# A change to a kernel

A Trainium2 kernel in raw Bass. Each change is traced through the code before it is run; then its result is given, and at the end why.

## The inputs

From the reference program:

~~~python
kernel_name = 'mk_gnn_preln_d4_gnn_r32_fa12d4'
~~~

The reference program's inputs, by name, type and shape:

~~~text
x: float32 [3125, 128]
src: int32 [100000]
dst: int32 [100000]
edge_attr_64: float32 [100000, 64]
edge_type_4: int32 [100000]
edge_weight: float32 [100000]
edge_weight1: float32 [100000, 1]
node_vec1: float32 [3125, 1]
L1_gnn_W: float32 [128, 128]
L1_gnn_att_src: float32 [8, 16]
L1_gnn_att_dst: float32 [8, 16]
L1_gnn_bias: float32 [128]
L2_gnn_W1: float32 [4, 128, 128]
L2_gnn_b1: float32 [128]
L2_gnn_W2: float32 [4, 128, 128]
L2_gnn_b2: float32 [128]
L2_gnn_W3: float32 [4, 128, 128]
L2_gnn_b3: float32 [128]
L3_gnn_Wq: float32 [128, 128]
L3_gnn_bq: float32 [128]
L3_gnn_Wk: float32 [128, 128]
L3_gnn_bk: float32 [128]
L3_gnn_Wv: float32 [128, 128]
L3_gnn_bv: float32 [128]
L3_gnn_We: float32 [64, 8]
L3_gnn_be: float32 [8]
L3_gnn_Wc1: float32 [1, 32]
L3_gnn_bc1: float32 [32]
L3_gnn_Wc2: float32 [32, 8]
L3_gnn_bc2: float32 [8]
L3_gnn_Wd1: float32 [1, 16]
L3_gnn_bd1: float32 [16]
L3_gnn_Wd2: float32 [16, 8]
L3_gnn_bd2: float32 [8]
L3_gnn_Wo: float32 [128, 128]
L3_gnn_bo: float32 [128]
L3_gnn_gamma: float32 [128]
L3_gnn_beta: float32 [128]
~~~

## The kernel

This version passes the check below. Parts that the changes do not touch are left out, as marked.

~~~python
import concourse.bass as bass
from concourse import mybir
from contextlib import ExitStack
F32 = mybir.dt.float32
I32 = mybir.dt.int32
BF16 = mybir.dt.bfloat16
ALU = mybir.AluOpType
ACT = mybir.ActivationFunctionType
AXX = mybir.AxisListType.X
P = 128
N = 3125
D = 128
W = -(-N // P)
NP = W * P
# ... lines 15 to 40 left out
S = sum(CAPS)
# ... lines 42 to 49 left out
class Chain:
    def __init__(self, engine, sem):
        self.engine, self.sem, self.n = engine, sem, 0
    def __call__(self, instruction):
        instruction.then_inc(self.sem, 1)
        self.n += 1
        self.engine.wait_ge(self.sem, self.n)
# ... lines 57 to 82 left out
def in_one_block(k, *stages):
    with k.nc.Block() as block:
        engines = {"sync": block.sync, "gpsimd": block.gpsimd, "vector": block.vector,
                   "scalar": block.scalar, "tensor": block.tensor}
        for name in engines:
            bodies = [stage[name] for stage in stages if name in stage]
            if bodies:
                @engines[name]
                def _(engine):
                    for body in bodies:
                        body(engine)
# ... lines 94 to 99 left out
def norm_steps(k, ctx, tag, src, dst, relu=True, loads=(), late=(), ahead=None, beside=None):
# ... lines 101 to 108 left out
    def vector(v):
# ... lines 110 to 120 left out
        if beside is not None:
            v.wait_ge(s_ld, 16 * len(loads))
            beside(v, step)
# ... lines 124 to 434 left out
def sort_by_dst(k, io, edges, unsorted):
# ... lines 436 to 442 left out
    with ExitStack() as ctx:
# ... lines 444 to 454 left out
        s_own, s_v, s_pos, s_list, s_back, s_kept, s_st, s_fin, s_z, s_w1 = (
            k.sem(f"sort_{name}") for name in ("own_made", "v", "places_made", "listed", "read_back", "kept",
                                               "stored", "reloaded", "dist_cleared", "dist_loaded"))
# ... lines 458 to 462 left out
        def if_unsorted(body):
            def run(engine):
                needed = engine.value_load(unsorted[0:1, 0:1], min_val=0, max_val=E)
                with engine.If(needed):
                    body(engine)
                with engine.Else():
                    engine.nop()
                engine.nop(nofuse=True)
# ... lines 471 to 540 left out
                         "gpsimd": if_unsorted(gpsimd), "sync": if_unsorted(sync)})
def attr_terms(k, io, ctx, unsorted, space):
    A = 64
    PAIRS = 4
    CHUNKS = 7
    GROUPS = EC // (2 * PAIRS * CHUNKS)
    per = 2 * PAIRS * CHUNKS
    chunks = GROUPS * CHUNKS
    attr = space[:, 0:2 * per * A].rearrange("p (q e a) -> p q e a", q=2, a=A)
    attr_t = k.sb(ctx, "attr_t", [P, 2, PAIRS, P])
    we2 = k.sb(ctx, "we_twice", [P, 2, HEADS])
    be = k.sb(ctx, "be_row", [1, per, HEADS])
    kept = k.sb(ctx, "attr_kept", [P, 2, per, HEADS])
    s_z, s_w = k.sem("attr_cleared"), k.sem("attr_weights_loaded")
    s_at = [k.sem(f"attr_loaded{q}") for q in range(2)]
    s_tr, s_cp, s_mm, s_ev = (k.sem(f"attr_{name}") for name in ("transposed", "copied", "terms_done", "terms_kept"))
    s_st = [k.sem(f"attr_terms_stored{q}") for q in range(2)]
    rest = E - (P - 1) * EC
    linear = k.nc.dram_tensor("attr_terms_by_edge", [P * EC, HEADS], F32).ap()
    view = linear.rearrange("(p e) r -> p e r", e=EC)
    turn_in = space[:, 0:TILE_COLS * HEADS].rearrange("p (c e h) -> p c e h", e=P, h=HEADS)
    turn_out = k.sb(ctx, "attr_turned", [P, 2, HEADS, P])
    whole, more = EC // P * P, EC - EC // P * P
    C7 = TILE_COLS // P
    s_back, s_turn, s_tkept = (k.sem(f"attr_{name}") for name in ("terms_read", "terms_turned", "turns_kept"))
    s_tst = [k.sem(f"attr_turns_stored{q}") for q in range(2)]
    def gpsimd(pool):
        pool.memset(we2[:, :, :], 0.0).then_inc(s_z, 1)
        pool.wait_ge(s_z, 1)
        pool.memset(attr[96:P, :, :, :], 0.0).then_inc(s_z, 1)
        pool.wait_ge(s_z, 2)
    def transposes(pe, c):
        g, n = divmod(c, CHUNKS)
        if n == 0:
            parts = sum(3 if h * per < rest else 2 for h in range(g % 2, g + 1, 2))
            pe.wait_ge(s_at[g % 2], 16 * parts)
        if c >= 2:
            pe.wait_ge(s_cp, c - 1)
        for a in range(PAIRS):
            e = n * 2 * PAIRS + 2 * a
            ins = pe.transpose(k.ps[c % 2][:, a * P:(a + 1) * P],
                               attr[:, g % 2, e:e + 2, :].rearrange("p a b -> p (a b)"), k.ident[:, :])
        ins.then_inc(s_tr, 1)
    def products(pe, c):
        g, n = divmod(c, CHUNKS)
        if n == 0:
            if g >= 2:
                pe.wait_ge(s_ev, g - 1)
            pe.matmul(k.ps[2 + g % 2][:, 0:per * HEADS], k.ones[0:1, :], be[:, :, :].rearrange("p e h -> p (e h)"),
                      start=True, stop=False)
        pe.wait_ge(s_cp, c + 1)
        for a in range(PAIRS):
            col = (n * PAIRS + a) * 2 * HEADS
            ins = pe.matmul(k.ps[2 + g % 2][:, col:col + 2 * HEADS], attr_t[:, c % 2, a, :],
                            we2[:, :, :].rearrange("p a b -> p (a b)"), start=False,
                            stop=n == CHUNKS - 1 and a == PAIRS - 1)
        ins.then_inc(s_mm, 1)
    def tensor(pe, first, last):
        if first == 0:
            pe.wait_ge(s_w, 48)
            transposes(pe, 0)
        for c in range(first, last):
            if c + 1 < chunks:
                transposes(pe, c + 1)
            products(pe, c)
    def scalar(act):
        for c in range(chunks):
            g, n = divmod(c, CHUNKS)
            act.wait_ge(s_tr, c + 1)
            if c >= 2:
                act.wait_ge(s_mm, c - 1)
            act.copy(attr_t[:, c % 2, :, :], k.ps[c % 2][:, :].rearrange("p (a b) -> p a b", b=P)).then_inc(s_cp, 1)
# ... lines 613 to 619 stand in the diff
            rows = P if c < EC // P else more
            for j in range(2):
                n = c * 2 + j
                if n >= 2:
                    pe.wait_ge(s_tkept, n - 1)
                for h in range(4):
                    ins = pe.transpose(k.ps[n % 2][:, h * P:h * P + rows], turn_in[0:rows, c, :, j * 4 + h],
                                       k.ident[0:rows, 0:rows])
                ins.then_inc(s_turn, 1)
    def keep_turns(act):
        for c in range(C7):
            rows = P if c < EC // P else more
            if c >= 2:
                act.wait_ge(s_tst[c % 2], 16 * (c // 2))
            for j in range(2):
                n = c * 2 + j
# ... lines 636 to 652 stand in the diff
            act.wait_ge(s_st[g % 2], 16 * (g // 2))
        act.copy(kept[:, g % 2, :, :], k.ps[2 + g % 2][:, 0:per * HEADS].rearrange("p (e h) -> p e h", h=HEADS))\
            .then_inc(s_ev, 1)
    def load(sp, table, g):
        q, e = g % 2, g * per
        if g >= 2:
            sp.wait_ge(s_tr, (g - 1) * CHUNKS)
        whole = table[0:(P - 1) * EC, :].rearrange("(p e) a -> p e a", e=EC)
        sp.dma_start(attr[0:112, q, :, :], whole[0:112, e:e + per, :]).then_inc(s_at[q], 16)
        sp.dma_start(attr[112:P - 1, q, :, :], whole[112:P - 1, e:e + per, :]).then_inc(s_at[q], 16)
        n = min(per, rest - e)
        if n > 0:
            at = (P - 1) * EC + e
            sp.dma_start(attr[P - 1:P, q, 0:n, :], table[at:at + n, :].rearrange("(p e) a -> p e a", p=1))\
                .then_inc(s_at[q], 16)
    def store(sp, g):
        sp.wait_ge(s_ev, g + 1)
        sp.dma_start(view[:, g * per:(g + 1) * per, :], kept[:, g % 2, :, :]).then_inc(s_st[g % 2], 16)
    def sync(sp):
        sp.wait_ge(s_z, 2)
        sp.dma_start(we2[0:A, 0, :], io["L3_gnn_We"]).then_inc(s_w, 16)
        sp.dma_start(we2[A:2 * A, 1, :], io["L3_gnn_We"]).then_inc(s_w, 16)
        with k.nc.allow_non_contiguous_dma(reason="one short row, once"):
            sp.dma_start(be[:, :, :], io["L3_gnn_be"].rearrange("(a b h) -> a b h", a=1, b=1)
                         .to_broadcast([1, per, HEADS])).then_inc(s_w, 16)
        needed = sp.value_load(unsorted[0:1, 0:1], min_val=0, max_val=E)
        def both(table):
            for g in range(GROUPS):
                load(sp, table, g)
                if g >= 2:
                    store(sp, g - 2)
            for g in range(GROUPS - 2, GROUPS):
                store(sp, g)
        with sp.If(needed):
            both(k.sorted_attr)
        with sp.Else():
            both(io["edge_attr_64"])
# ... lines 690 to 697 stand in the diff
PER_WINDOW = P // J
AJ = W * J
BATCH = 8
HALVES = 2
TURN = BATCH * HALVES
VISITS = -(-(TE + BLOCKS + W * (TURN - 1)) // P) * P
TO_KEY = 32
class BlockCounts:
    CHUNKS = [(n, min(PSUM_BANK, VISITS - n)) for n in range(0, VISITS, PSUM_BANK)]
    PREP, DEG_WINDOWS, DEG_PARTS = (4, 5, 6, 7), 3, 5
    def __init__(self, k, const, rows):
        self.k, self.rows = k, rows
        f16 = mybir.dt.float16
        C7 = TILE_COLS // P
        self.at_aj = k.sb(const, "block_iota", [P, W, J], f16)
        self.visit_no = k.sb(const, "visit_iota", [P, VISITS], f16)
        self.tile_at = k.sb(const, "tile_numbers", [P, C7])
        self.vals = k.sb(const, "tile_values", [P, 4, TILE_COLS], BF16)
        self.up = k.sb(const, "tiles_up", [P, 2, P], BF16)
        self.down = k.sb(const, "degrees_down", [P, 2, P])
        self.one16 = k.sb(const, "one_row", [1, P], BF16)
        self.last_f = k.sb(const, "tile_last", [P, C7])
        self.near_d = k.sb(const, "degree_iota", [P, self.DEG_PARTS * P], f16)
        self.level = k.sb(const, "level_starts", [P, 3])
        self.deg_level = k.sb(const, "degree_levels", [P, W])
        self.key = k.sb(const, "visit_key", [P, VISITS])
        self.low_src = k.sb(const, "visit_low_src", [P, VISITS], BF16)
        self.table = k.sb(const, "visit_banks", [1, VISITS // BATCH], I32)
        self.group_i = k.sb(const, "window_groups", [1, W + 1], I32)
        self.iota16 = k.sb(const, "count_iota", [P, P], BF16)
        self.zero = k.sb(const, "count_zero", [1, PSUM_BANK], BF16)
        self.full = k.sb(const, "full_tiles", [P, 2, 3])
        self.pick = k.sb(const, "first_tile_pick", [P, W + 1])
        with ExitStack() as prep:
            self.junk = k.sb(prep, "count_junk", [P, PSUM_BANK])
            self.win = k.sb(prep, "window_visits", [P, 4, W])
            self.win_i = k.sb(prep, "window_visits_i", [P, W], I32)
            self.col = k.sb(prep, "block_columns", [P, 2, 3])
            self.sel = k.sb(prep, "block_select", [P, W])
            self.first_of = k.sb(prep, "block_first_of_window", [P, 2])
            self.jump = k.sb(prep, "block_jumps", [P, 2, P], BF16)
            self.minus = k.sb(prep, "block_minus", [P, 2, P], BF16)
            self.place = k.sb(prep, "block_bank", [P, 2, P], BF16)
            self.past = k.sb(prep, "block_past", [P, 2, VISITS], BF16)
            self.tile = k.sb(prep, "visit_tile", [P, VISITS], f16)
            self.sel_tile = k.sb(prep, "visit_select", [P, C7, VISITS], BF16)
            self.vals_i = k.sb(prep, "tile_values_i", [P, TILE_COLS], I32)
            self.bank_f = k.sb(prep, "visit_bank", [1, VISITS])
            self.packed = k.sb(prep, "visit_packed_banks", [1, VISITS // BATCH])
        with ExitStack() as late:
            self.step_h = k.sb(late, "tile_steps_high", [P, C7, P], BF16)
            self.step_l = k.sb(late, "tile_steps_low", [P, C7, P + 1], BF16)
            self.last_b = k.sb(late, "tile_last_batch", [P, 2, C7])
            self.over = k.sb(late, "tiles_behind", [P, 2, C7, self.DEG_PARTS * P], BF16)
            self.inside = k.sb(late, "degree_inside", [P, W])
            self.upto = k.sb(late, "edges_up_to", [P, W])
            self.deg_junk = k.sb(late, "degree_junk", [P, PSUM_BANK])
        ring = ExitStack()
        self.hot_aj = k.sb(ring, "hot_block", [P, HALVES, BATCH, AJ], BF16)
        self.hot_s = k.sb(ring, "hot_low_src", [P, HALVES, BATCH, P], BF16)
        self.crow = k.sb(ring, "count_rows", [P, 2, W, P])
        ring.close()
        (self.s_io, self.s_cv, self.s_full, self.s_fsum, self.s_off, self.s_bank, self.s_sel, self.s_out, self.s_taken,
         self.s_up, self.s_steps, self.s_over, self.s_deg, self.s_in, self.s_upto, self.s_shift, self.s_hot, self.s_used,
         self.s_sum, self.s_row, self.s_z, self.s_dv) = (
            k.sem(f"count_{name}") for name in
            ("iotas", "v", "full_counted", "full_spread", "jumps_made", "past_made", "visits_selected", "prepared",
             "prepared_taken", "tiles_up", "steps_made", "behind_made", "degrees_summed", "degrees_inside", "upto_made",
             "degrees_shifted", "hot", "used", "window_summed", "row_copied", "zero_set", "degree_steps"))
        self.s_st = [k.sem(f"count_stored{q}") for q in range(2)]
        self.outs = [(what, c) for what in ("off", "key", "src", "bank") for c in range(len(self.CHUNKS))]
    def gpsimd(self, pool):
        C7 = TILE_COLS // P
# ... lines 771 to 787 left out
        C7 = TILE_COLS // P
# ... lines 789 to 868 left out
            v.tensor_copy(self.bank_f[:, cols], ps[0:1, :]).then_inc(self.s_taken, 1)
        v.wait_ge(self.s_taken, 4 * n)
        place = self.bank_f[0:1, :].rearrange("p (n g) -> p n g", g=BATCH)
        step(v.tensor_copy(self.packed[:, :], place[:, :, BATCH - 1]))
        for g in range(BATCH - 2, -1, -1):
            step(v.scalar_tensor_tensor(self.packed[:, :], self.packed[:, :], float(PER_WINDOW), place[:, :, g], ALU.mult,
                                        ALU.add))
        step(v.tensor_copy(self.table[:, :], self.packed[:, :]))
        v.nop(nofuse=True).then_inc(self.s_z, 1)
    def degrees(self, v):
        step = Chain(v, self.s_dv)
        self.stored(v)
        k, C7 = self.k, TILE_COLS // P
        half = TILE_COLS // 2
        step(v.memset(self.step_l[:, :, P:P + 1], 1.0))
        for n, to in ((0, self.step_h[:, :, :]), (1, self.step_l[:, :, 0:P])):
            for h in range(2):
                v.wait_ge(self.s_steps, n * 2 + h + 1)
                cols = slice(h * half, (h + 1) * half)
                step(v.tensor_tensor(self.deg_junk[:, 0:half], k.ps[4 + n * 2 + h][:, 0:half], self.vals[:, n, cols],
                                     ALU.subtract))
                for c in range(C7):
                    a, b = max(c * P, h * half), min((c + 1) * P, (h + 1) * half)
                    if a < b:
                        step(v.tensor_copy(to[:, c, a - c * P:b - c * P], self.deg_junk[:, a - h * half:b - h * half]))
        v.nop(nofuse=True).then_inc(self.s_upto, 1)
        def behind(n):
            if n >= 2:
                v.wait_ge(self.s_deg, (n - 1) * self.DEG_PARTS)
            step(v.tensor_scalar(self.last_b[:, n % 2, :], self.last_f[:, :], float(-n * self.DEG_PARTS * P), None, ALU.add))
            for c in range(C7):
                ins = v.tensor_scalar(self.over[:, n % 2, c, :], self.near_d[:, :], self.last_b[:, n % 2, c:c + 1], None,
                                      ALU.is_ge)
            ins.then_inc(self.s_over, 1)
        def inside(n):
            for w in range(n * self.DEG_PARTS, (n + 1) * self.DEG_PARTS):
                at = self.k.ps[self.PREP[w % 4]]
                v.wait_ge(self.s_deg, w + 1)
                v.tensor_scalar(self.deg_junk[:, w % 4 * P:(w % 4 + 1) * P], at[:, 0:P], self.deg_level[:, w:w + 1], None,
                                ALU.is_le, ALU.add, accum_out=self.inside[:, w:w + 1]).then_inc(self.s_in, 1)
                v.tensor_copy(self.upto[:, w:w + 1], at[:, P:P + 1]).then_inc(self.s_in, 1)
        parts = W // self.DEG_PARTS
        behind(0)
        for n in range(parts):
            if n + 1 < parts:
                behind(n + 1)
            inside(n)
        v.wait_ge(self.s_in, 2 * W)
        step(v.scalar_tensor_tensor(self.upto[:, :], self.upto[:, :], float(P), self.inside[:, :], ALU.mult, ALU.add))
        v.nop(nofuse=True).then_inc(self.s_upto, 1)
        v.wait_ge(self.s_shift, 1)
        step(v.tensor_tensor(k.deg[:, :], self.upto[:, :], k.ps[4][:, 0:W], ALU.subtract))
        v.nop(nofuse=True).then_inc(self.s_deg, 1)
    def first_tiles(self, pe):
        pe.wait_ge(self.s_full, 1)
        pe.matmul(self.k.ps[7][:, 0:W + 1], self.k.ones[:, :], self.pick[:, :], start=True, stop=True)\
            .then_inc(self.s_fsum, 1)
    def prepare_sums(self, pe):
        C7, n = TILE_COLS // P, len(self.CHUNKS)
        pe.wait_ge(self.s_bank, 1)
        for i, (what, c) in enumerate(self.outs):
            ps, cols = self.number(i)
            if i >= len(self.PREP):
                pe.wait_ge(self.s_taken, i - len(self.PREP) + 1)
            if i == n:
                pe.wait_ge(self.s_sel, 1)
            left = {"off": self.jump, "key": self.minus, "bank": self.place}.get(what)
            blocks = [(left[:, h, :], self.past[:, h, cols]) for h in range(2)] if left is not None else []
            values = [(self.vals[:, f, t * P:(t + 1) * P], self.sel_tile[:, t, cols])
                      for f in {"key": (0, 1, 2), "src": (3,)}.get(what, ()) for t in range(C7)]
            parts = blocks + values
# ... lines 940 to 946 stand in the diff
        pe.wait_ge(self.s_row, (W + 1) * PER_WINDOW)
        for n in range(2):
            for h in range(2):
                to = k.ps[4 + n * 2 + h]
                a, b = h * half, (h + 1) * half
                pe.matmul(to[:, 0:half], self.up[:, 0, :], self.vals[:, n, a:b], start=True, stop=False)
# ... lines 953 to 958 stand in the diff
            if at == 0:
                pe.wait_ge(self.s_over, part + 1)
            if w >= 4:
                pe.wait_ge(self.s_in, 2 * (w - 3))
            to = k.ps[self.PREP[w % 4]]
            cols = slice(at * P, (at + 1) * P)
            for c in range(C7):
                pe.matmul(to[:, 0:P + 1], self.over[:, part % 2, c, cols], self.step_l[:, c, :], start=c == 0, stop=False)
                pe.matmul(to[:, 0:P], self.over[:, part % 2, c, cols], self.step_h[:, c, :], start=False, stop=False)
            for n in range(2):
                ins = pe.matmul(to[:, 0:P], self.one16[:, :], self.vals[0:1, n, 0:P], start=False, stop=n == 1)
            ins.then_inc(self.s_deg, 1)
        pe.wait_ge(self.s_upto, 2)
        pe.matmul(k.ps[4][:, 0:W], self.down[:, 0, :], self.upto[:, :], start=True, stop=False)
        pe.matmul(k.ps[4][:, 1:W], self.down[:, 1, :], self.upto[:, 0:W - 1], start=False, stop=True)\
            .then_inc(self.s_shift, 1)
    def one_hots(self, v):
        every = v.value_load(self.group_i[0:1, W:W + 1], min_val=1, max_val=VISITS // TURN)
        with v.Fori(0, every) as m:
            for h in range(HALVES):
                v.wait_ge(self.s_used, m * HALVES + (h + 1))
                v.nop(nofuse=True)
                for n in range(BATCH):
                    v.tensor_scalar(self.hot_aj[:, h, n, :], self.at_aj[:, :, :].rearrange("p a j -> p (a j)"),
                                    self.key[:, bass.ds(m * TURN + (h * BATCH + n), 1)], None, ALU.is_equal)
                v.tensor_tensor(self.hot_s[:, h, :, :],
                                bc(self.low_src[:, bass.ds(m * TURN + h * BATCH, BATCH)].unsqueeze(2), [P, BATCH, P]),
                                bc(self.iota16[:, :].unsqueeze(1), [P, BATCH, P]), ALU.is_equal).then_inc(self.s_hot, 1)
    def sums(self, pe):
        k = self.k
        pe.wait_ge(self.s_z, 1)
        pe.sem_inc(self.s_used, HALVES)
        pe.sem_inc(self.s_row, PER_WINDOW)
        with pe.Fori(0, W) as w:
            first = pe.value_load(self.group_i[0:1, bass.ds(w, 1)], min_val=0, max_val=VISITS // TURN - 1)
            behind = pe.value_load(self.group_i[0:1, bass.ds(w + 1, 1)], min_val=1, max_val=VISITS // TURN)
            for b in range(PER_WINDOW):
                pe.wait_ge(self.s_row, w * PER_WINDOW + b + 1)
                pe.nop(nofuse=True)
                pe.matmul(k.ps[b][:, 0:AJ], self.zero[:, 0:P], self.zero[:, 0:AJ], start=True, stop=False)
            with pe.Fori(first, behind) as m:
                for h in range(HALVES):
                    banks = pe.value_load(self.table[0:1, bass.ds(m * HALVES + h, 1)], min_val=0,
                                          max_val=PER_WINDOW ** BATCH - 1)
                    pe.wait_ge(self.s_hot, m * HALVES + (h + 1))
                    pe.nop(nofuse=True)
                    for n in range(BATCH):
                        bank = banks // PER_WINDOW ** n
                        if n + 1 < BATCH:
                            bank = bank % PER_WINDOW
                        ins = pe.matmul(k.psum[:, bass.ds(bank * PSUM_BANK, AJ)], self.hot_s[:, h, n, :],
                                        self.hot_aj[:, h, n, :], start=False, stop=False)
                    ins.then_inc(self.s_used, 1)
            for b in range(PER_WINDOW):
                pe.matmul(k.ps[b][:, 0:AJ], self.zero[:, 0:P], self.zero[:, 0:AJ], start=False, stop=True)\
                    .then_inc(self.s_sum, 1)
    def over_windows(self, engine, body):
        with engine.Fori(0, W // 2) as i:
            for q in range(2):
                body(i * 2 + q, q, i)
        body(W - 1, 0, W // 2)
    def keep_rows(self, act):
        def keep(w, q, i):
            act.wait_ge(self.s_st[q], i * 16 + 16)
            for b in range(PER_WINDOW):
                act.wait_ge(self.s_sum, w * PER_WINDOW + b + 1)
                act.nop(nofuse=True)
                act.copy(self.crow[:, q, :, b * J:(b + 1) * J],
                         self.k.ps[b][:, 0:AJ].rearrange("p (a j) -> p a j", j=J)).then_inc(self.s_row, 1)
        self.over_windows(act, keep)
    def store_rows(self, sp):
        for s in self.s_st:
            sp.sem_inc(s, 16)
        def store(w, q, i):
            sp.wait_ge(self.s_row, (w + 2) * PER_WINDOW)
            sp.nop(nofuse=True)
# ... lines 1035 to 1041 stand in the diff
@own_semaphores
def sort_count_filter(k, io, first, inner, edges, h, tiles, rec, pos, unsorted):
    node, wgt, rows, rows1 = edges
    C7 = TILE_COLS // P
    per = PSUM_BANK // P
    space = k.sb(inner, "attr_space", [P, 2 * 56 * 64])
    attr = attr_terms(k, io, inner, unsorted, space)
    last = k.sb(inner, "last_row_pick", [P, P])
    idle = k.sb(inner, "src_idle", [P, EC])
    ranking = ExitStack()
    s_io, s_cv, s_pos, s_rows, s_turn, s_tile, s_last = (
        k.sem(name) for name in ("idle_made", "src_v", "src_places_made", "tile_rows_cast", "tiles_turned", "tiles_kept",
                                 "last_row_spread"))
    s_sent = k.pool_dma_sems("src_sent")
    counts = BlockCounts(k, inner, rows)
    key = k.sb(ranking, "src_key", [P, EC])
    typ = k.sb(ranking, "src_type", [P, EC])
    tmp = k.sb(ranking, "src_tmp", [P, EC], I32)
    rowsf = k.sb(ranking, "tile_rows_f", [P, 2, C7, P])
    light_key = k.sb(ranking, "light_key", [P, EC])
    pairs = pair_places(k, ranking, key[:, :], node[:, 1, :], tmp[:, :], typ[:, :], light_key[:, :],
                        rowsf[:, :, :, :].rearrange("p f c e -> p (f c e)"), (s_turn, 2))
    ranks = places(k, "sort_src", ranking, light_key[:, :], W, pos[:, :], idle[:, :], True, start=k.start_src, bank=6,
                   ready=s_pos, first=pairs["ranks"], spread=pairs["spread"], all_keys=key[:, :], where=tmp)
    ranking.close()
    inner.close()
    filter_sums = filter_stages(k, io, first, h, tiles, tiles[:, 2, 0:EC], counts)
    def gpsimd(pool):
        attr["gpsimd"](pool)
        pool.iota(idle[:, :], [[1, EC]], base=TT * P, channel_multiplier=0,
                  allow_small_or_imprecise_dtypes=True).then_inc(s_io, 1)
        counts.gpsimd(pool)
        pool.wait_ge(k.s_list_pads, 16 * CH)
        pool.wait_ge(s_pos, 1)
        send_edges(pool, s_sent, rec, pos, k.list_src)
    def vector(v):
        for f in range(2):
            v.tensor_copy(rowsf[:, f, :, :], rows[:, f, :, :]).then_inc(s_rows, 1)
        v.tensor_scalar(last[:, :], k.pid[:, 0:1].to_broadcast([P, P]), float(P - 1), None, ALU.is_equal)\
            .then_inc(s_rows, 1)
        step = Chain(v, s_cv)
        step(v.tensor_copy(typ[:, :], node[:, 2, :]))
        step(v.tensor_copy(rec[:, :, 3], node[:, 1, :]))
        step(v.scalar_tensor_tensor(rec[:, :, 0], rec[:, :, 3], float(TYPES), typ[:, :], ALU.mult, ALU.add))
        step(v.tensor_copy(rec[:, :, 1], node[:, 0, :]))
        step(v.tensor_copy(rec[:, :, 2], wgt))
        high_part(v, step, key[:, :], tmp[:, :], node[:, 0, :])
        v.wait_ge(s_io, 1)
        ranks["vector"](v)
        v.wait_ge(s_last, 1)
        counts.prepare(v)
        counts.one_hots(v)
    def scalar(act):
        for f in range(3):
            for h, n in ((0, PSUM_BANK), (1, TILE_COLS - PSUM_BANK)):
                act.wait_ge(s_turn, f + 1)
# ... lines 1098 to 1103 stand in the diff
                pe.wait_ge(s_rows, f + 1)
            for c in range(C7):
                ins = pe.transpose(k.ps[2 * f + c // per][:, c % per * P:(c % per + 1) * P],
                                   rowsf[:, f, c, :] if f < 2 else rows1[:, c, :], k.ident[:, :])
            ins.then_inc(s_turn, 1)
        pe.wait_ge(s_rows, 3)
        pe.wait_ge(s_tile, 6)
        for h, n in ((0, PSUM_BANK), (1, TILE_COLS - PSUM_BANK)):
            ins = pe.matmul(k.ps[4 + h][:, 0:n], last[:, :], tiles[:, 1, h * PSUM_BANK:h * PSUM_BANK + n],
                            start=True, stop=True)
        ins.then_inc(s_last, 1)
        attr["tensor"](pe, 0, 16)
        pairs["tensor"](pe)
        attr["tensor"](pe, 16, 60)
        ranks["tensor"](pe)
# ... lines 1119 to 1131 stand in the diff
    H1 = 16
    wd1 = k.sb(ctx, "wd1_all", [P, H1])
    bd1 = k.sb(ctx, "bd1_all", [P, H1])
    wd2 = k.sb(ctx, "wd2_all", [P, H1 * HEADS])
    bd2 = k.sb(ctx, "bd2_all", [P, HEADS])
    hid = k.sb(ctx, "dist_hidden", [P, 2, EC])
    dterm = k.sb(ctx, "dist_term", [P, HEADS, EC])
    s_w, s_hid, s_ac, s_st = (k.sem("dist_weights_loaded"), k.sem("dist_hidden_made"), k.sem("dist_steps"),
                              k.sem("dist_stored"))
    flat = lambda name: io[name].rearrange("a b -> (a b)").partition_broadcast(P)
    vec = lambda name: io[name].partition_broadcast(P)
    loads = [(wd1, flat("L3_gnn_Wd1")), (bd1, vec("L3_gnn_bd1")), (wd2, flat("L3_gnn_Wd2")), (bd2, vec("L3_gnn_bd2"))]
    def hidden(act, units):
        for j in units:
            if j == 0:
                act.wait_ge(s_w, 16 * len(loads))
            if j >= 2:
                act.wait_ge(s_ac, HEADS * (j - 1))
            act.activation(hid[:, j % 2, :], dist, ACT.Relu, bias=bd1[:, j:j + 1], scale=wd1[:, j:j + 1]).then_inc(s_hid, 1)
    def vector(v):
        for j in range(H1):
            v.wait_ge(s_hid, j + 1)
            for h in range(HEADS):
                weight = wd2[:, j * HEADS + h:j * HEADS + h + 1]
                if j == 0:
                    ins = v.tensor_scalar(dterm[:, h, :], hid[:, 0, :], weight, bd2[:, h:h + 1], ALU.mult, ALU.add)
                else:
                    v.wait_ge(s_ac, (j - 1) * HEADS + h + 1)
                    ins = v.scalar_tensor_tensor(dterm[:, h, :], hid[:, j % 2, :], weight, dterm[:, h, :],
                                                 ALU.mult, ALU.add)
                ins.then_inc(s_ac, 1)
    def load(sp):
        for to, what in loads:
            sp.dma_start(to[:, :], what).then_inc(s_w, 16)
    def store(sp):
        sp.wait_ge(s_ac, HEADS * H1)
        sp.dma_start(k.dist_terms, dterm[:, :, :]).then_inc(s_st, 16)
    def stored(sp):
        sp.wait_ge(s_st, 16)
    return {"load": load, "vector": vector, "scalar": hidden, "store": store, "stored": stored, "units": H1,
            "room": dterm[:, :, :].rearrange("p h e -> p (h e)"), "left": (s_st, 16)}
def by_step(ap):
    return ap.rearrange("p (c g) -> p g c", c=CH)
def in_loop_order(ap):
    return ap.rearrange("p (g c) -> p g c", c=CH)
def visits(k, ctx, tiles):
    win = k.sb(ctx, "visit_window", [P, T])
    win_src = k.win_src
    node = k.sb(ctx, "visit_nodes", [P, 2, T])
    past = k.sb(ctx, "visit_past", [P, 2, T])
    from_b = k.sb(ctx, "visit_starts", [P, W + 1])
    tile_no = k.sb(ctx, "visit_number", [P, T])
    packed = k.sb(ctx, "visit_packed", [1, T // G])
    s_v, s_past, s_win, s_src, s_dst, s_ws = (k.sem(f"visit_{name}") for name in
                                              ("v", "past", "windows", "src", "dst", "src_windows"))
    def vector(v):
        step = Chain(v, s_v)
        step(v.memset(win[:, :], 1.0))
        step(v.tensor_tensor_scan(tile_no[:, :], win[:, :], win[:, :], -1.0, ALU.mult, ALU.add))
        step(v.tensor_tensor(from_b[:, :], k.first_dst[:, :], k.iota[:, 0:W + 1], ALU.add))
        v.memset(win[:, :], 0.0).then_inc(s_win, 1)
        v.memset(win_src[:, :], -1.0).then_inc(s_ws, 1)
        v.tensor_copy(node[:, 0, :], tiles[:, 0, 0:T]).then_inc(s_src, 1)
        v.tensor_copy(node[:, 1, :], tiles[:, 1, 0:T]).then_inc(s_dst, 1)
        for b in range(1, W):
            mask = past[:, b % 2, :]
            if b >= 3:
                v.wait_ge(s_src, b - 1)
                v.wait_ge(s_dst, b - 1)
            v.tensor_scalar(mask, tile_no[:, :], from_b[:, b:b + 1], None, ALU.is_ge).then_inc(s_past, 1)
            v.wait_ge(s_win, b)
# ... lines 1203 to 1335 left out
def window_sums(k, tag, stream, shares, loads=(), beside=None):
    steps = T // (R * G)
    with ExitStack() as ctx:
# ... lines 1339 to 1345 left out
        def gpsimd(pool):
            gather_nodes(k, pool, beside.run.nodes, k.node_rows, s_node)
# ... lines 1348 to 1362 left out
        def vector(v):
# ... lines 1364 to 1379 left out
            beside.terms(v)
            v.wait_ge(s_ld, 16 * len(loads))
            for n in range(OwnRows.PARTS):
                for r in range(R):
                    group(steps - OwnRows.PARTS + n, r)
                beside.part(v, n)
            v.wait_ge(beside.s_part, 2 * OwnRows.PARTS)
# ... lines 1387 to 1407 left out
        in_one_block(k, {"gpsimd": gpsimd, "sync": sync, "vector": vector, "tensor": tensor, "scalar": beside.exp})
# ... lines 1409 to 1527 left out
def slot_rows(k, ctx, room, left):
    C7 = -(-T // P)
# ... lines 1530 to 1537 left out
    s_tr, s_kept, s_set, s_wall, s_st = (k.sem(f"slots_{name}") for name in ("turned", "kept", "set", "walls", "stored"))
    per = PSUM_BANK // P
    wide = lambda c: min(P, T - c * P)
    bank = k.ps[7]
# ... lines 1542 to 1545 left out
    def turn(pe, m):
# ... lines 1547 to 1608 left out
    return {"turn": turn, "batches": len(batches), "turn_ends": turn_ends, "scalar": scalar, "ends_of_chunks": ends_of_chunks,
            "walls": walls, "sync": sync}
class PairBlocks:
# ... lines 1612 to 1640 left out
    def sums(self, pe, a, q, p):
        for j in self.part(p):
            b, place = self.window(j), (q * S + j) % self.PLACES
            if j == self.first[b]:
                pe.wait_ge(self.s_kept, a * KD + (b + 1))
            pe.wait_ge(self.s_hot, a * (2 * S) + (2 * j + 2))
            pe.nop(nofuse=True)
            pe.matmul(self.bank(b), self.hot_d[:, place, :], self.hot_w[:, place, :], start=j == self.first[b],
                      stop=j + 1 == self.first[b + 1]).then_inc(self.s_used, 1)
# ... lines 1650 to 1665 left out
        sp.nop(nofuse=True)
# ... lines 1667 to 1684 left out
def edge_rows(k, tag, table_src, cols_src, by_dst, cols_dst, consume, finish, turned, run, spread=False, keep_rows=None,
              pick=None, picked=None, beside=None):
    steps = T // (R * G)
    AHEAD = R - 1
    with ExitStack() as ctx:
# ... lines 1690 to 1692 left out
        pairs = beside(ctx) if beside is not None else None
# ... lines 1694 to 1700 left out
        def over_groups(engine, body):
            if pairs is None:
                with engine.Fori(0, steps // 2) as j:
# ... lines 1704 to 1711 left out
            with engine.Fori(0, half) as j:
# ... lines 1713 to 1732 left out
        def vector(v):
# ... lines 1734 to 1742 left out
            def group(n, r, i, par, pair):
# ... lines 1744 to 1758 left out
                if r == 2:
                    turned.scan(v, i)
                    run.sums(v, i, par)
# ... lines 1762 to 1764 left out
            run.sums(v, steps, steps % 2)
# ... lines 1766 to 1768 left out
            run.sums(v, steps + 1, (steps + 1) % 2)
# ... lines 1770 to 1801 left out
        def tensor(pe):
# ... lines 1803 to 1807 left out
            def group(n, r, i, par, pair):
# ... lines 1809 to 1820 left out
                if r == 2:
                    pe.wait_ge(run.s_out, i * 2 + 4)
                    turned.turn(pe, i, par)
                if pair is not None:
                    pairs.sums(pe, *pair[0:3])
# ... lines 1826 to 1828 left out
            turned.turn(pe, steps, steps % 2)
# ... lines 1830 to 1899 left out
class Turned:
# ... lines 1901 to 1919 left out
    def end(self, which, chunks):
        n = len(range(*chunks.indices(CH)))
        return bc(self.ends[0:1, which, chunks].unsqueeze(1), [1, HEADS, n])
# ... lines 1923 to 1934 left out
        sp.nop(nofuse=True)
# ... lines 1936 to 1948 left out
    def turn(self, pe, i, par):
# ... lines 1950 to 1970 left out
        later, earlier = slice(1, CH), slice(0, CH - 1)
# ... lines 1972 to 1996 left out
        both = lambda make: [make(f).then_inc(self.s_v, 1) for f in range(2)]
# ... lines 1998 to 2006 left out
        later, earlier = slice(1, CH), slice(0, CH - 1)
# ... lines 2008 to 2025 left out
class RunningSums:
    FLOOR = -120.0
    def __init__(self, k, tag, ctx, turned, room):
# ... lines 2029 to 2036 left out
        (self.s_set, self.s_drop, self.s_exp, self.s_sum, self.s_back, self.s_out, self.s_st, self.s_join, self.s_end,
         self.s_factor, self.s_row, self.s_col, self.s_far, self.s_code, self.s_hot, self.s_less, self.s_part,
         self.s_seen) = (
            k.sem(f"{tag}_{name}") for name in
            ("set", "dropped", "factors", "summed", "turned_back", "staged", "stored", "join_steps", "ends", "join_factors",
# ... lines 2042 to 2074 left out
    def sums(self, v, i, par):
        q = 1 - par
        v.wait_ge(self.s_exp, i + 1)
        v.wait_ge(self.s_back, i + 1)
        v.wait_ge(self.s_sum, i + 1)
        v.nop(nofuse=True)
        v.tensor_tensor_scan(self.sum[:, q, :], self.drop[:, 0:P], self.drop[:, P:2 * P], self.sum[:, 1 - q, P - 1:P],
                             ALU.mult, ALU.add).then_inc(self.s_sum, 1)
# ... lines 2083 to 2100 left out
        sp.nop(nofuse=True)
# ... lines 2102 to 2179 left out
        self.both = k.sb(ctx, f"{tag}_node_less", [P, 2, W, HEADS])
    def of_nodes(self, v, tops, sums):
        k, both = self.k, self.both
# ... lines 2183 to 2195 left out
        step(v.tensor_tensor(sums, both[:, 0, :, :], both[:, 1, :, :], ALU.add))
# ... lines 2197 to 2215 left out
class ToSlots:
# ... lines 2217 to 2221 left out
    def turn(self, pe, n):
# ... lines 2223 to 2238 left out
def filter_stages(k, io, ctx, h, tiles, dist, counted):
# ... lines 2240 to 2272 left out
    def load(sp, w, free):
        if free:
            sp.wait_ge(s_used[w % U], free)
        sp.dma_start(cnt[:, w % U, :], k.counts[w, :, :]).then_inc(s_ld[w % U], 16)
# ... lines 2277 to 2281 left out
    def sync(sp):
# ... lines 2283 to 2291 left out
        terms["stored"](sp)
# ... lines 2293 to 2312 left out
        for p, bank in enumerate(bank_order[r]):
# ... lines 2314 to 2350 left out
    def tensor(pe):
        for r in range(ROUNDS):
            for n, w in enumerate(of_src[r]):
# ... lines 2354 to 2371 left out
                if r == ROUNDS - 1 and 4 <= n < 4 + 2 * slots["batches"] and n % 2 == 0:
                    slots["turn"](pe, (n - 4) // 2)
# ... lines 2374 to 2377 left out
def layer_gat(k, io):
# ... lines 2379 to 2384 left out
    with ExitStack() as outer:
# ... lines 2386 to 2392 left out
        before = outer.enter_context(ExitStack())
        edge = k.sb(before, "pair_edges", [P, W * S, RS])
        pair_iota = k.sb(before, "pair_iota", [P, BLOCK])
        with ExitStack() as ctx:
# ... lines 2397 to 2411 left out
            norm = norm_steps(k, ctx, "ln1", k.x, h, loads=loads, late=late, beside=score_columns)
# ... lines 2413 to 2430 left out
        with ExitStack() as ctx:
            edge_rows(k, "l1_edges", t_src, D + HEADS, by_dst, AD, consume, finish, turned, run, spread=True, keep_rows=kept,
                      beside=lambda inner: PairBlocks(k, inner, edge, pair_iota))
        before.close()
        with ExitStack() as ctx:
            share = k.sb(ctx, "l1_shares", [P, T, HEADS])
            with ExitStack() as inner:
# ... lines 2438 to 2450 left out
                def tensor(pe):
                    run.turned_ends(pe, TG % 2, False)
                    run.turn_codes(pe, range(4))
                    for n in range(ToSlots.STEPS):
                        pe.wait_ge(shares.s_exp, -(-(n + 1) * ToSlots.U * Turned.PIECES // TG))
                        to_share.turn(pe, n)
# ... lines 2457 to 2460 left out
            sums = k.sb(ctx, "l1_sums", [P, 2, W, HEADS])
# ... lines 2462 to 2464 left out
            window_sums(k, "l1_sum", kept, share,
                        loads=[(h2[:, :, :], rows_in(t_src)[:, :, 0:D]),
                               (bias[:, :], io["L1_gnn_bias"].partition_broadcast(P))],
                        beside=OwnRows(k, "l1", run, sums[:, 0, :, :], sums[:, 1, :, :], by_dst[:, :, HEADS:2 * HEADS],
                                       h2[:, :, :], bias))
            def finish(v, step):
                per_head = lambda ap: bc(ap.unsqueeze(3), [P, W, HEADS, C])
                step(v.tensor_tensor(h2[:, :, :], h2[:, :, :], feature_sums(k), ALU.add))
                step(v.tensor_tensor(heads(h2[:, :, :]), heads(h2[:, :, :]), per_head(sums[:, 1, :, :]), ALU.mult))
# ... lines 2474 to 2476 left out
def layer_relational(k, io):
# ... lines 2478 to 2486 left out
    after = [slots[n * (len(slots) - 4) // (FIXED * R)] for n in range(FIXED * R)]
    table = nc.dram_tensor("l2_table", [NP, TYPES * D], F32).ap()
    with ExitStack() as ctx:
# ... lines 2490 to 2514 left out
        def turn(pe):
# ... lines 2516 to 2548 left out
        in_one_block(k, {name: norm[name] for name in ("sync", "vector", "scalar")},
                     {"tensor": turn, "vector": keep_turned, "scalar": keep_total}, {"sync": norm["loaded"]})
# ... lines 2551 to 2564 left out
        number = lambda engine: engine.value_load(supers_i[0:1, 0:1], min_val=FIXED + 1, max_val=SUPERS)
# ... lines 2566 to 2687 left out
def layer_attention(k, io, out):
    nc = k.nc
    t_q = nc.dram_tensor("l3_q", [NP, D], F32).ap()
    with ExitStack() as outer:
# ... lines 2692 to 2701 left out
        with ExitStack() as ctx:
# ... lines 2703 to 2725 left out
            with ExitStack() as inner:
                whole = EC // P * P
                with ExitStack() as first:
# ... lines 2729 to 2748 left out
                    norm = norm_steps(k, first, "ln3", k.x, h, loads=loads, late=late, beside=ends)
# ... lines 2750 to 2822 left out
def program(nc, io, out):
    with ExitStack() as ctx:
        k = Core(nc)
        k.psum = ctx.enter_context(nc.psum_tensor("psum", [P, 8 * PSUM_BANK], F32))
# ... lines 2827 to 2834 left out
        k.before = k.sb(ctx, "before", [P, P])
# ... lines 2836 to 2843 left out
        k.counts = nc.dram_tensor("counts", [W, P, NP], F32).ap()
        k.attr_terms = nc.dram_tensor("attr_terms", [P, TILE_COLS // P, HEADS, P], F32).ap()
# ... lines 2846 to 2884 left out
def kernel(**inputs):
# ... lines 2886 to 2891 left out
    for name in _INS:
        a = _np.ascontiguousarray(inputs[name])
        arrays[f"in_{name}"] = a
        io[name] = nc.dram_tensor(f"in_{name}", a.shape, _mybir.dt.from_np(a.dtype), kind="ExternalInput").ap()
# ... lines 2896 to 2899 left out
~~~

## The check

Each version is built for the chip and then run in the instruction-level simulator with its race detector on. The run must end, and the outputs must be finite and agree with the reference within bounds. A version can fail by a data race, a semaphore race, a deadlock, NaN or inf, wrong values, a read of memory that it has not written, or a refusal by the build. The simulator fills memory that was never written with NaN and refuses most reads of bytes that still belong to an earlier tile. The race detector takes semaphore waits and drains, with what follows from them, as order. Queue order serves between TensorE's matmuls and transposes, except in the row-tile case below; on another engine it does not order a compute instruction's write after an earlier compute instruction's read, whatever the distance. It also counts as data races, when nothing orders them, two engines on one PSUM bank and 32-partition quadrant, reads included; two matmuls from different row tiles of one tiling mode into one bank and quadrant; and two Pool instructions in which different Q7 cores both read or both write the same 16 partitions, the cores being counted from each operand's start partition. A wait on an engine's compute instruction covers its earlier compute instructions. Most reads of SBUF or PSUM bytes last written under another tensor's name are refused, padding included.

## Change 1, to the kernel above

~~~diff
--- before.py
+++ after.py
@@ -613,7 +613,6 @@
             if n == 1 and g > 0:
                 keep(act, g - 1)
         keep(act, GROUPS - 1)
-        keep_turns(act)
     def turn(pe):
         pe.wait_ge(s_back, 32)
         for c in range(C7):
@@ -636,17 +635,21 @@
                 act.wait_ge(s_turn, n + 1)
                 act.copy(turn_out[:, c % 2, j * 4:(j + 1) * 4, 0:rows],
                          k.ps[n % 2][:, :].rearrange("p (h t) -> p h t", t=P)[:, :, 0:rows]).then_inc(s_tkept, 1)
-    def store_turns(sp):
+        turns_stored(act)
+    def turns_stored(engine):
+        for q in range(2):
+            engine.wait_ge(s_tst[q], 16 * len(range(q, C7, 2)))
+    def read_back(sp):
         sp.dma_start(turn_in[:, 0:EC // P, :, :],
                      linear[0:whole * P, :].rearrange("(c q e) h -> q c e h", q=P, e=P)).then_inc(s_back, 16)
         sp.dma_start(turn_in[0:more, EC // P, :, :],
                      linear[whole * P:EC * P, :].rearrange("(q e) h -> q e h", e=P)).then_inc(s_back, 16)
+    def store_turns(sp):
         for c in range(C7):
             rows = P if c < EC // P else more
             sp.wait_ge(s_tkept, (c + 1) * 2)
             sp.dma_start(k.attr_terms[:, c, :, 0:rows], turn_out[:, c % 2, :, 0:rows]).then_inc(s_tst[c % 2], 16)
-        for q in range(2):
-            sp.wait_ge(s_tst[q], 16 * len(range(q, C7, 2)))
+        turns_stored(sp)
     def keep(act, g):
         act.wait_ge(s_mm, (g + 1) * CHUNKS)
         if g >= 2:
@@ -690,8 +693,9 @@
         sp.nop(nofuse=True)
         for q in range(2):
             sp.wait_ge(s_st[q], 16 * (GROUPS // 2))
-        store_turns(sp)
-    return {"gpsimd": gpsimd, "tensor": tensor, "turn": turn, "scalar": scalar, "sync": sync, "chunks": chunks,
+        read_back(sp)
+    return {"gpsimd": gpsimd, "tensor": tensor, "turn": turn, "scalar": scalar, "sync": sync, "keep_turns": keep_turns, "store_turns": store_turns,
+            "terms_kept": (s_ev, GROUPS), "chunks": chunks,
             "kept": s_tkept, "groups": C7 * 2}
 J = 16
 BLOCKS = NP // J
@@ -940,7 +944,7 @@
             for m, (left, right) in enumerate(parts):
                 ins = pe.matmul(ps, left, right, start=m == 0, stop=m == len(parts) - 1)
             ins.then_inc(self.s_out, 1)
-    def degree_sums(self, pe):
+    def degree_sums(self, pe, beside):
         k, C7 = self.k, TILE_COLS // P
         half = TILE_COLS // 2
         pe.wait_ge(self.s_up, 1)
@@ -953,6 +957,7 @@
                 more = min(b + P, TILE_COLS) - (a + P)
                 pe.matmul(to[:, 0:more], self.up[:, 1, :], self.vals[:, n, a + P:a + P + more], start=False, stop=True)\
                     .then_inc(self.s_steps, 1)
+        beside(pe)
         pe.wait_ge(self.s_upto, 1)
         for w in range(W):
             part, at = divmod(w, self.DEG_PARTS)
@@ -1035,7 +1040,6 @@
             sp.dma_start(self.k.counts[:, :, bass.ds(w * P, P)].rearrange("a p d -> p a d"), self.crow[:, q, :, :])\
                 .then_inc(self.s_st[q], 16)
         self.over_windows(sp, store)
-        self.stored(sp)
     def stored(self, engine):
         for q in range(2):
             engine.wait_ge(self.s_st[q], 16 * len(range(q, W, 2)) + 16)
@@ -1098,6 +1102,7 @@
                 act.copy(tiles[:, f, h * PSUM_BANK:h * PSUM_BANK + n], k.ps[2 * f + h][:, 0:n]).then_inc(s_tile, 1)
         attr["scalar"](act)
         counts.keep_rows(act)
+        attr["keep_turns"](act)
     def tensor(pe):
         for f in range(3):
             if f < 2:
@@ -1119,13 +1124,15 @@
         attr["tensor"](pe, 60, attr["chunks"])
         counts.first_tiles(pe)
         counts.prepare_sums(pe)
-        attr["turn"](pe)
+        pe.wait_ge(*attr["terms_kept"])
+        counts.sums(pe)
+        counts.degree_sums(pe, attr["turn"])
         pe.wait_ge(attr["kept"], attr["groups"])
-        counts.sums(pe)
-        counts.degree_sums(pe)
     def sync(sp):
         attr["sync"](sp)
         counts.store_rows(sp)
+        attr["store_turns"](sp)
+        counts.stored(sp)
     in_one_block(k, {"gpsimd": gpsimd, "vector": vector, "scalar": scalar, "tensor": tensor, "sync": sync},
                  filter_sums)
 def dist_terms(k, io, ctx, dist):
~~~

### Trace

1. The hunks, in order.
 - `scalar` of attr_terms loses `keep_turns(act)`.
 - `keep_turns` gains a final `turns_stored(act)`, waiting on `s_tst[0..1]`.
 - `store_turns` splits: `read_back` issues the two DMAs into `turn_in` (`s_back`), and `store_turns` keeps the stores of `turn_out`.
 - attr `sync` ends with `read_back`; the dict gains `keep_turns`, `store_turns` and `terms_kept` = `(s_ev, GROUPS)`.
 - `degree_sums` takes `beside`, called after the `s_steps` matmuls and before `s_upto`.
 - `store_rows` loses `self.stored(sp)`.
 - ScalarE: `keep_rows`, then `keep_turns`.
 - TensorE: wait `s_ev`, `sums`, `degree_sums` with `turn`, then wait `kept`.
 - sync: `store_rows`, `store_turns`, `counts.stored`.

2. ScalarE order. It now runs the attribute copies, all of `keep_rows`, then `keep_turns`. Does anything need the turns before `keep_rows`? `keep_rows` needs `s_st` (16 seeded by sync) and `s_sum` from TensorE's `sums`. TensorE reaches `sums` after `s_ev >= GROUPS`, whose last increment is `keep(act, GROUPS - 1)`, before `keep_rows`. That last `keep` waits on `s_st[g % 2]` of attr, signalled by stores sync issues inside `both`. No edge returns to the turns.

3. Can the new sync order hang? Sync runs its stores, waits for them, issues `read_back` without waiting, seeds `s_st`, runs the row stores on `s_row`, then `store_turns`.
 - First trip, c=0: `sp.wait_ge(s_tkept, 2)` needs two ScalarE copies, which need `s_turn` 1 and 2. TensorE's `turn` emits these after `s_back >= 32`, already under way.
 - c=2: ScalarE waits `s_tst[0] >= 16`, from store 0, which needs only `s_tkept >= 2`.
 - Last c: TensorE waits `s_tkept >= n-1`, one group back in the same bank.
 The chain always points backwards, so no cycle appears.

4. Can `degree_sums` block before reaching `beside`? It waits `s_up` and `s_row >= (W+1)*PER_WINDOW`. With P=128 and J=16, PER_WINDOW is 8; W = 25, so the value is 208: 8 seeded plus 25·8 = 200 copies, all in `keep_rows` before `keep_turns`. Its banks are 4 to 7. VectorE in `degrees` waits `s_steps` 1 to 4, emitted before `beside`, and raises `s_upto`, waited after it. VectorE does not block `turn`.

5. PSUM. `turn` writes `k.ps[n % 2]`, banks 0 and 1, with no wait for n=0 and 1. Could ScalarE still be reading window sums there? `pe.wait_ge(self.s_row, (W + 1) * PER_WINDOW)` follows every `keep_rows` copy, so these reads are finished. Meanwhile VectorE reads banks 4 to 7 and ScalarE reads 0 and 1, so the engines are on separate banks. The Trainium skill's PSUM page makes bank and quadrant the unit of collision.

6. Does `sums` now enter banks still in use? It zeroes banks 0 to 7. Banks 0 and 1 held chunk transposes, banks 2 and 3 attribute terms. `pe.wait_ge(*attr["terms_kept"])` waits for ScalarE's last `keep`, which follows all its copies of banks 0 and 1. Banks 4 to 7 belong to `prepare`; `pe.wait_ge(self.s_z, 1)` comes after VectorE's `s_taken` wait. The replacement wait covers what the old `kept` wait implied.

7. After `degree_sums`, the wait for `kept` at 2·C7 precedes the filter's TensorE work, so bank 0 and 1 reads by ScalarE have ended. The last transposes have few rows but start at partition 0, as do the K=1 matmuls, so no second row tile shares a bank.

8. SBUF: `turn_in` is a view of `space`. `read_back` writes it early and it must live through `sums`. The last attribute transposes precede the stores that sync waited for, so the write is ordered after those reads. `space` is the first tensor of `inner` that `sort_count_filter` adds; the BlockCounts tensors `hot_aj`, `crow`, `over` and `step_l` are placed while `space` and `turn_out` are open, so they lie elsewhere. Ranking tensors likewise. The new overlap in time inside `inner` touches no shared bytes.

9. The filter's tensors may reuse `inner`'s bytes, since `inner.close()` precedes `filter_stages`. Formerly turns finished before the counts, so `counts.stored` implied them. Who can now enter early?
 - sync: `turns_stored(sp)` and `counts.stored(sp)` both precede its filter body. Closed.
 - ScalarE: the new `turns_stored(act)` covers the DMA reads of `turn_out`; its own copies and TensorE's reads are earlier. Closed.
 - TensorE writes only PSUM, after `kept`.
 - VectorE: `degrees` waits `self.stored(v)` and later `s_deg` and `s_shift`, raised after `turn`. That covers the reads of `turn_in` and all but the last ScalarE copy, but not the last stores. In `dist_terms` its first write to `dterm` waits `s_hid`, raised by ScalarE after `turns_stored(act)`. That path is closed.

10. Could VectorE or Pool write another filter tensor before `s_hid`? `visits` starts with an unguarded `v.memset(win[:, :], 1.0)`. Where it is called, and at which place in the filter's vector body, stands in lines 2240 to 2350, left out. If it ran between `degrees` and the distance terms over bytes of `turn_out`, it would race with the last store. The printed lines do not show that order, so the point stays open as a risk.

11. Semaphores. `s_tst[q]` has one store outstanding per parity: ScalarE waits 16·(c//2) before the copies that release the next, so no value is met by two different DMAs. New waits at `16 * len(range(q, C7, 2))` are final totals on both engines. `s_ev` rises only from ScalarE. The count-store totals in `stored` are unchanged.

12. Early crossing of `counts.stored(sp)`: moving it after `store_turns` delays nothing that `store_turns` needs, and the filter's loads of `k.counts` still follow it. `k.attr_terms` is complete before sync leaves its body, so later readers remain covered. No new operand type or allocation is introduced.

13. Weighing: deadlock, PSUM and semaphores close by count. The riskiest new access is the late store from `turn_out` against filter tensors on the same bytes; `turns_stored(act)` together with `s_hid`, and `turns_stored(sp)`, close the visible paths. The remaining doubt is an unseen VectorE write, which would be a data race. The forecast is a pass.

Verdict before the run: it passes the check (chance of passing: 71 in 100).

### Result

The version passed the check. It also gave the right result on a Trainium2 chip.

## Why change 1 passed

A near version failed with a data race:

~~~text
PsumBankConflict: PSUM bank conflict (core 0): PE WRITE(psum) and the earlier Activation READ(psum) both use PSUM bank 3, partitions 0-31, and nothing orders them: the earlier instruction is Activation instruction #144 and engine PE is only synchronized with Activation instructions through #143.
Prior Instruction I-14719 : ACT TensorCopy wait:S[attr_terms_stored1]>=96 out=[dt.float32@attr_kept_set+448:[[896, 128], [1, 448]]] in=[dt.float32@psum_set+1536:[[4096, 128], [1, 448]]]  update:S[attr_terms_kept]++1
[cut]
~~~

From that version to this one:

~~~diff
--- before.py
+++ after.py
@@ -695,5 +695,6 @@
             sp.wait_ge(s_st[q], 16 * (GROUPS // 2))
         read_back(sp)
-    return {"gpsimd": gpsimd, "tensor": tensor, "turn": turn, "scalar": scalar, "sync": sync, "keep_turns": keep_turns, "store_turns": store_turns, "chunks": chunks,
+    return {"gpsimd": gpsimd, "tensor": tensor, "turn": turn, "scalar": scalar, "sync": sync, "keep_turns": keep_turns, "store_turns": store_turns,
+            "terms_kept": (s_ev, GROUPS), "chunks": chunks,
             "kept": s_tkept, "groups": C7 * 2}
 J = 16
@@ -1124,4 +1125,5 @@
         counts.first_tiles(pe)
         counts.prepare_sums(pe)
+        pe.wait_ge(*attr["terms_kept"])
         counts.sums(pe)
         counts.degree_sums(pe, attr["turn"])
~~~

Moving `attr["turn"]` into `degree_sums` takes two orderings away from the start of `counts.sums(pe)`: the turns themselves and `pe.wait_ge(attr["kept"], attr["groups"])`. That old wait also covered ScalarE's earlier copies out of banks 2 and 3. `sums` opens each window with zeroing matmuls into `k.ps[b]` for b = 0 to 7, bank 3 included.

The near version had no replacement. Its message gives the earlier access: an Activation copy into `attr_kept_set` from `psum_set+1536`, which is bank 3, after `attr_terms_stored1` >= 96. As 96 = 16·(g // 2) with g odd, g = 13, the last group (GROUPS = 14). TensorE was ordered only through Activation #143, likely the last chunk copy covered by `s_cp`; #144 is that last `keep`. The later write is likely the zeroing matmul of `sums`, since its line is cut.

This version exports `"terms_kept": (s_ev, GROUPS)` and adds `pe.wait_ge(*attr["terms_kept"])` before `sums`. `s_ev` is raised only by `keep`, so its last value covers group 13's read and, ScalarE's earlier instructions being covered too, all chunk copies. The deciding rule, that two engines on one bank and quadrant need an order even with a read, is in the check, the message and the Trainium skill's PSUM page.

The trace in hindsight. The forecast was right, and step 6 decided it: it names the reads of banks 2 and 3 and closes them with the `s_ev` wait, the very line the near version lacked.

Step 9 is false in "all but the last ScalarE copy": the last trip of `turn` waits `s_tkept` >= n - 1 with n = 2·C7 - 1, so 2·C7 - 2 copies are covered and the last two are not. The later `s_hid` argument still covers `dterm`.

Step 9's place for `degrees` rests on left-out lines. Step 10 left a VectorE write over `turn_out` open; the pass shows no such race in the simulator. The right result on the chip is a separate run.

To carry over. When a block of work moves past a consumer of PSUM banks, list every earlier read that its waits covered by implication, here the last `keep` of bank 3, and check that a wait before the new first write still covers each one.
